# A change to a kernel

A Trainium2 kernel in raw Bass. Each change is traced through the code before it is run; then its result is given, and at the end why.

## The inputs

The reference program's inputs, by name, type and shape:

~~~text
x: float32 [32, 128, 2048]
cond_128: float32 [32, 128]
fside_S_0: float32 [128]
L0_cond_weight: float32 [128, 32, 9]
L0_cond_c_weight: float32 [128, 128]
L1_cond_W0: float32 [128, 128]
L1_cond_b0: float32 [128]
L1_cond_W1: float32 [128, 128]
L1_cond_b1: float32 [128]
L1_cond_W2: float32 [128, 8]
L1_cond_b2: float32 [8]
L1_cond_weight: float32 [8, 128, 128, 1]
L1_cond_bias_k: float32 [8, 128]
L2_cond_W0: float32 [128, 128]
L2_cond_b0: float32 [128]
L2_cond_W1: float32 [128, 128]
L2_cond_b1: float32 [128]
L2_cond_W2: float32 [128, 8]
L2_cond_b2: float32 [8]
L2_cond_weight: float32 [8, 128, 128, 1]
L2_cond_bias_k: float32 [8, 128]
L3_cond_weight: float32 [128, 32, 9]
L3_cond_c_weight: float32 [128, 128]
~~~

## The kernel

This version passes the check below. Parts that the changes do not touch are left out, as marked.

~~~python
from contextlib import ExitStack
import concourse.bass as bass
from concourse import mybir
F32 = mybir.dt.float32
F32R = mybir.dt.float32r
ALU = mybir.AluOpType
ACT = mybir.ActivationFunctionType
AX = mybir.AxisListType
N, C, L = 32, 128, 2048
G = 4
GC = C // G
TAPS, PAD = 9, 4
PH = C // GC
S = L // PH
SHIFTS = TAPS + PH - 1
TURNS = 3 * SHIFTS
K = 8
D = 128
DMA = 16
RELAY = G * DMA
SQ = 32
RUNS = 4
ATT = 2 * K
BIAS = 2 * G + 1
MIXED = K + 1
SAMPLES = N // G
PLANED = 2
def conditioned_residual_kernel(nc, x, cond, side, conv0_w, ctx0_w, mix1, mix2, conv3_w, ctx3_w, out):
    ctx = ExitStack()
    with ctx:
        def sb(name, shape, dt=F32):
            return ctx.enter_context(nc.sbuf_tensor(name, shape, dt))
        def sem(name):
            return ctx.enter_context(nc.semaphore(name))
        x_in = [sb(f"x_in{i}", [C, L]) for i in range(2)]
        x_planes = sb("x_planes", [C, PH, S])
        x_hi = [sb(f"x_hi{i}", [C, PH, S + 2], F32R) for i in range(2)]
        x_lo = [sb(f"x_lo{i}", [C, PH, S + 2], F32R) for i in range(2)]
        y_hi = sb("y_hi", [C, G, S], F32R)
        y_lo = sb("y_lo", [C, G, S], F32R)
        z_hi = sb("z_hi", [C, PH, S + 2], F32R)
        z_lo = sb("z_lo", [C, PH, S + 2], F32R)
        out_taps = sb("out_taps", [C, G, S])
        out_planes = sb("out_planes", [C, PH, S])
        out_sb = [sb(f"out_sb{i}", [C, L]) for i in range(2)]
        taps_hi = [sb(f"taps_hi{l}", [C, SHIFTS, C], F32R) for l in range(2)]
        taps_lo = [sb(f"taps_lo{l}", [C, SHIFTS, C], F32R) for l in range(2)]
        mix1_w = sb("mix1_w", [C, K, C])
# ... lines 49 to 58 left out
        bias_tab = sb("bias_tab", [C, N, BIAS])
# ... lines 60 to 95 left out
        ps = ctx.enter_context(nc.psum_tensor("ps", [C, 8, 512], F32))
# ... lines 97 to 147 left out
        halo_done = sem("halo_done")
        x0_halves = [sem(f"x0_half{h}") for h in range(2)]
        x_loaded = [sem(f"x_loaded{i}") for i in range(2)]
        x1_planed = sem("x1_planed")
        x_planed = sem("x_planed")
        x_hi_done = sem("x_hi_done")
        x_lo_done = sem("x_lo_done")
        conv0_done = sem("conv0_done")
        y_hi_done = sem("y_hi_done")
        y_lo_done = sem("y_lo_done")
        mats_step = sem("mats_step")
        prod_done = sem("prod_done")
        prod_summed = sem("prod_summed")
        prod_hi_done = sem("prod_hi_done")
        prod_lo_done = sem("prod_lo_done")
        mix_w_spread = [sem(f"mix_w_spread{i}") for i in range(2)]
        mix_done = sem("mix_done")
        z_hi_done = sem("z_hi_done")
        z_lo_done = sem("z_lo_done")
        conv3_done = sem("conv3_done")
        out_act = sem("out_act")
        out_dve = sem("out_dve")
        out_relaid = sem("out_relaid")
        out_woven = sem("out_woven")
        halves_woven = sem("halves_woven")
        last_conv_done = [sem(f"last_conv_done{h}") for h in range(2)]
# ... lines 174 to 179 left out
        def wait(eng, s, value):
            if not isinstance(value, int) or value > 0:
                eng.wait_ge(s, value)
        class Step:
            def __init__(self, half, parity):
                self.half, self.parity, self.i = half, parity, 2 * half + parity
            def has(self, d):
                return not isinstance(self.half, int) or 0 <= self.i + d < N
            def at(self, i):
                return isinstance(self.half, int) and self.i == i
            def par(self, d):
                return (self.parity + d) % 2
            def pair(self, d):
                return self.half + (self.parity + d) // 2
        LOOP = (2, (N - 4) // 2)
        ALL = [Step(i // 2, i % 2) for i in range(N + 1)]
        def bank(t, d):
            return G * t.par(d)
        def prod_at(t, d):
            if t.at(-d):
                return ps[:, 6:7, 384:512]
            if t.at(1 - d):
                return ps[:, 0:1, 0:C]
            return ps[:, bank(t, d - 1):bank(t, d - 1) + G, 0:C]
        def planes(buf, s):
            return buf[:, PH * s.start:PH * s.stop].rearrange("c (s p) -> c p s", p=PH)
        def half(h):
            return slice(h * S // 2, (h + 1) * S // 2)
        z_last = (x_hi[0], x_lo[0])
        def z_home(t, d):
            return z_last if t.at(N - 1 - d) else (z_hi, z_lo)
        HALF = S // 2
        last_taps = x_in[0][:, 0:2 * HALF].rearrange("c (g s) -> c g s", g=2)
        last_mid = x_in[1][:, :].rearrange("c (h g s) -> c h g s", h=2, g=G)
        last_out = x_planes[:, :, :].rearrange("c p s -> c (p s)").rearrange("c (h g s) -> c h g s", h=2, g=G)
        def blocks(mid):
            return mid.rearrange("c (p o b) -> c b o p", p=PH, o=SQ // PH)
        def columns_of(mid):
            return mid.rearrange("c (p r j) -> c j p r", p=PH, r=SQ)
        def positions(run):
            return run.rearrange("c (j s p) -> c j p s", s=SQ, p=PH)
        def last_bank(h):
            return G * (1 - h)
        def phase_columns(w, l, p):
            view = w[l][:, p:p + TAPS, :]
            return view[:, :, GC * p:GC * p + GC] if l == 0 else view[:, :, p:C:PH]
        def rows(r):
            return slice(GC * r, GC * r + GC)
        @block.sync
        def _(sp):
            def load_x(t, d):
                b = t.i + d
                if isinstance(b, int) and b - 2 < PLANED:
                    wait(sp, x_lo_done, b - 1)
                else:
                    sp.wait_ge(x_planed, b - 1 - PLANED)
                sp.dma_start(x_in[t.par(d)][:, :], x[b]).then_inc(x_loaded[t.par(d)], DMA)
            def relay_out(t, d, phases=range(PH)):
                b = t.i + d
                sp.wait_ge(out_act, 2 * (b + 1))
                sp.wait_ge(out_dve, 2 * (b + 1))
                wait(sp, out_woven, b)
                for p in phases:
                    sp.dma_start(out_planes[:, p, :], out_taps[p:C:PH, :, :]).then_inc(out_relaid, DMA)
            def store(t, d):
                b = t.i + d
                sp.wait_ge(out_woven, b + 1)
                sp.dma_start(out[b].rearrange("(g o) x -> o g x", g=G), out_sb[t.par(d)][:, :]).then_inc(out_stored[t.par(d)], DMA)
            def spread_mix_w(t, d, phases=range(PH)):
                b = t.i + d
                sp.wait_ge(prod_hi_done, b + 1)
                sp.wait_ge(prod_lo_done, b + 1)
                wait(sp, mix_done, PH * (b - 1))
                for p in phases:
                    sp.dma_start(mix_w[t.par(d)][rows(p), :, :, :].rearrange("o g h z -> o g (h z)").bitcast(F32),
                                 prod[:, :, :].rearrange("m h z -> m (h z)").bitcast(F32))\
                      .then_inc(mix_w_spread[t.par(d)], DMA)
            def one(t):
                if t.has(-2):
                    relay_out(t, -2)
                if t.has(3):
                    load_x(t, 3)
                if t.at(2):
                    spread_mix_w(t, 0)
                if t.has(-2):
                    store(t, -2)
                if t.has(1) and not t.at(1):
                    spread_mix_w(t, 1)
# ... lines 268 to 279 left out
            sp.dma_start(mix1_w[:, :, :], mix1[6].rearrange("k o i -> o k i")).then_inc(mix1_arrived, DMA)
            sp.dma_start(x_in[1][:, :], x[1]).then_inc(x_loaded[1], DMA)
            zero = Step(0, 0)
            spread_mix_w(zero, 0, range(2))
# ... lines 284 to 289 left out
            def store_group(h, g):
                if h == 0 and g >= 2:
                    sp.wait_ge(last_runs[h], g + 1)
                else:
                    sp.wait_ge(last_biased[h], g + 1)
                sp.dma_start(out[N - 1, rows(g), h * L // 2:(h + 1) * L // 2].rearrange("o (i x) -> o i x", i=RUNS),
                             last_out[:, h, g, :]).then_inc(out_stored[1], DMA)
            store_group(0, 2)
            store_group(0, 3)
# ... lines 299 to 308 left out
        def _(pool):
            def plane_x(t, d):
                b = t.i + d
                pool.wait_ge(x_loaded[t.par(d)], DMA * (t.pair(d) + t.par(d)))
                pool.wait_ge(x_lo_done, b)
                pool.wait_ge(x_hi_done, b)
                pool.tensor_copy(x_planes[:, :, :], planes(x_in[t.par(d)], slice(0, S))).then_inc(x_planed, 1)
            def weave_out(t, d):
                b = t.i + d
                pool.wait_ge(out_relaid, RELAY * (b + 1))
                if b + 3 < N:
                    pool.wait_ge(mats_step, 2 * K * (b + 4))
                wait(pool, out_stored[t.par(d)], DMA * t.pair(d))
                pool.tensor_copy(out_sb[t.par(d)][:, :].rearrange("c (s p) -> c p s", p=PH), out_planes[:, :, :])\
                    .then_inc(out_woven, 1)
            def first_planes(t, d):
                pool.wait_ge(x_loaded[t.par(d)], DMA * (t.pair(d) + t.par(d)))
                pool.wait_ge(x_hi_done, 2)
                pool.wait_ge(x_lo_done, 2)
                for h in range(2):
                    if h == 0:
                        pool.wait_ge(z_hi_done, 1)
                    else:
                        pool.wait_ge(y_hi_done, G + 1)
                        pool.wait_ge(prod_lo_done, 2)
                    last = pool.tensor_copy(x_planes[:, :, half(h)], planes(x_in[t.par(d)], half(h)))
                last.then_inc(x_planed, 1)
            def one(t):
                if t.has(1):
                    plane_x(t, 1)
                if t.has(-2):
                    weave_out(t, -2)
            pool.memset(y_hi[:, 0, :].bitcast(F32), 0.0).then_inc(zeros_done, 1)
            pool.memset(ident[:, :], 0.0).then_inc(ident_step, 1)
            pool.wait_ge(ident_step, 1)
            pool.affine_select(out=ident[:, :], in_=ident[:, :], compare_op=ALU.not_equal, fill=1.0, base=0,
                               pattern=[[-1, C]], channel_multiplier=1).then_inc(ident_step, 1)
            pool.memset(ones[:, :], 1.0).then_inc(ident_step, 1)
            for w in (taps_hi[0], taps_lo[0]):
                pool.memset(w[:, 0:PH - 1, :].bitcast(F32), 0.0).then_inc(taps_zeroed[0], 1)
                pool.memset(w[:, TAPS:SHIFTS, :].bitcast(F32), 0.0).then_inc(taps_zeroed[0], 1)
            for buf in x_hi + x_lo + [z_hi, z_lo]:
                pool.memset(buf[:, :, 0:S + 2:S + 1].bitcast(F32), 0.0).then_inc(halo_done, 1)
            pool.memset(key_pair[:, K:2 * K], 0.0).then_inc(key_zeroed, 1)
            pool.memset(att_block, 0.0).then_inc(att_padded, 1)
            for n, m in enumerate((mix1, mix2)):
                pool.dma_start(key_w[n], m[4]).then_inc(key_w_in, DMA)
                pool.dma_start(key_b[:, K * n:K * n + K], m[5].rearrange("(a k) -> a k", a=1)).then_inc(key_b_in, DMA)
            for l, m in enumerate((mix1, mix2)):
                pool.dma_start(bias_k[K * l:K * l + K, :], m[7]).then_inc(bias_k_in, DMA)
            first_planes(ALL[1], 1)
            for t in ALL[2:N]:
                one(t)
        HALOS = 6
        @block.scalar
        def _(act):
            def high_x(t, d):
                b, p = t.i + d, t.par(d)
                act.wait_ge(x_planed, b + 1 - PLANED)
                act.wait_ge(conv0_done, G * (b - 1))
                act.activation(x_hi[p][:, :, 1:S + 1], x_planes[:, :, :], ACT.Copy).then_inc(x_hi_done, 1)
            def plane_x1(h):
                act.wait_ge(x_loaded[1], DMA)
                act.activation(x_planes[:, :, half(h)], planes(x_in[1], half(h)), ACT.Copy).then_inc(x1_planed, 1)
            def high_x1():
                act.wait_ge(x1_planed, 2)
                act.activation(x_hi[1][:, :, 1:S + 1], x_planes[:, :, :], ACT.Copy).then_inc(x_hi_done, 1)
            def high_y(t):
                b = t.i
                for g in range(G):
                    act.wait_ge(conv0_done, G * b + g + 1)
                    act.activation(y_hi[:, g, :], ps[:, bank(t, 0) + g, :], ACT.Identity,
                                   bias=bias_tab[:, b, g:g + 1]).then_inc(y_hi_done, 1)
            def high_z(t):
                b = t.i
                if t.at(0):
                    act.wait_ge(bias_tab_done, 3)
                for h in range(2):
                    act.wait_ge(mix_done, PH * b + 2 * h + 2)
                    k = bank(t, 0) + 2 * h
                    act.activation(z_home(t, 0)[0][:, 2 * h:2 * h + 2, 1:S + 1], ps[:, k:k + 2, :], ACT.Identity,
                                   bias=bias_tab[:, b, 2 * G:BIAS]).then_inc(z_hi_done, 1)
            def evac_out(t, d):
                b = t.i + d
                wait(act, out_relaid, RELAY * b)
                for g in range(2):
                    act.wait_ge(conv3_done, G * b + g + 1)
                    act.activation(out_taps[:, g, :], ps[:, bank(t, d) + g, :], ACT.Identity,
                                   bias=bias_tab[:, b, G + g:G + g + 1]).then_inc(out_act, 1)
            def taps_high(l, p):
                act.wait_ge(taps_zeroed[l], 4)
                act.wait_ge(taps_raw_step[l], 2)
                act.activation(phase_columns(taps_hi, l, p), taps_raw[l][:, :, :], ACT.Copy)\
                   .then_inc(taps_hi_done[l], 1)
            def spread_first():
                act.wait_ge(prod_hi_done, 1)
                act.wait_ge(prod_lo_done, 1)
                for p in range(2, PH):
                    act.dma_start(mix_w[0][rows(p), :, :, :].rearrange("o g h z -> o g (h z)").bitcast(F32),
                                  prod[:, :, :].rearrange("m h z -> m (h z)").bitcast(F32))\
                       .then_inc(mix_w_spread[0], DMA)
            def gelus(m):
                act.wait_ge(hidden_psum, m + 1)
                act.wait_ge(mlp_cols_done, 1)
                for l in range(2):
                    o, h = hid[l][m], ps[:, 6, 64 + 32 * (2 * m + l):96 + 32 * (2 * m + l)]
                    if m == 1:
                        o = o.rearrange("c (a n) -> c a n", a=G)
                        h = h.rearrange("c (a n) -> c a n", a=1).to_broadcast([C, G, N])
                    act.activation(o, h, ACT.Gelu, bias=mlp_b[l][m]).then_inc(hidden_done, 1)
            def mix2_transposed(h):
                act.wait_ge(mix2T_psum, h + 1)
                act.activation(mix2_wT[:, 4 * h:4 * h + 4, :].rearrange("i k o -> i (k o)"), ps[:, 4 + h, :],
                               ACT.Copy).then_inc(mix2T_done, 1)
            def one(t):
                if t.has(0):
                    high_y(t)
                if t.has(1):
                    high_x(t, 1)
                if t.at(N - 1):
                    high_z(t)
                    evac_out(t, -1)
                else:
                    evac_out(t, -1)
                    high_z(t)
            def relay_last():
                act.wait_ge(out_act, 2 * (N - 1))
                act.wait_ge(out_dve, 2 * (N - 1))
                act.wait_ge(out_woven, N - 2)
                for p in range(2, PH):
                    act.dma_start(out_planes[:, p, :], out_taps[p:C:PH, :, :]).then_inc(out_relaid, DMA)
            def evac_last():
                for g in range(2, G):
                    act.wait_ge(last_conv_done[0], g + 1)
                    act.activation(last_taps[:, g - 2, :], ps[:, last_bank(0) + g, 0:HALF], ACT.Identity,
                                   bias=bias_tab[:, N - 1, G + g:G + g + 1]).then_inc(last_evac, 1)
            def bias_last():
                for g in range(G):
                    act.wait_ge(last_runs[1], g + 1)
                    o = last_out[:, 1, g, :]
                    act.activation(o, o, ACT.Identity, bias=bias_tab[:, N - 1, G + g:G + g + 1])\
                       .then_inc(last_biased[1], 1)
            def weave_half(h):
                if h == 0:
                    act.wait_ge(out_relaid, RELAY * (N - 1))
                    act.wait_ge(out_stored[0], DMA * (N // 2 - 1))
                o = out_sb[0][:, h * L // 2:(h + 1) * L // 2]
                act.activation(o.rearrange("c (s p) -> c p s", p=PH), out_planes[:, :, half(h)], ACT.Copy)\
                   .then_inc(halves_woven, 1)
            def store_woven():
                act.wait_ge(halves_woven, 2)
                act.dma_start(out[N - 2, :, L // 2:L].rearrange("(g o) x -> o g x", g=G), out_sb[0][:, L // 2:L])\
                   .then_inc(out_stored[0], DMA)
            def product_out(t, d):
                act.wait_ge(prod_lo_done, t.i + d)
                act.wait_ge(prod_done, G * (t.i + d + 1))
                act.activation(prod_sum[:, :], prod_at(t, d)[:, 0, :], ACT.Copy).then_inc(prod_summed, 1)
            act.dma_start(conv_in[0], conv0_w).then_inc(conv_w_in[0], DMA)
            act.dma_start(cond_in, cond).then_inc(cond_arrived, DMA)
# ... lines 468 to 480 left out
            for r in range(G):
                at = (GC + SAMPLES) * r
                act.activation(own_samples[rows(r), :], ident[rows(r), at:at + SAMPLES], ACT.Copy).then_inc(own_done, 1)
            act.wait_ge(condT_psum, 1)
            act.activation(condT, ps[:, 6, 0:N], ACT.Copy).then_inc(condT_done, 1)
            for p in range(PH):
                taps_high(0, p)
            act.wait_ge(mlp_cols_psum, 1)
            act.activation(mlp_col[:, N:N + 5], ps[:, 6, N:N + 5], ACT.Copy).then_inc(mlp_cols_done, 1)
            gelus(0)
            gelus(1)
            act.activation(soft[0:1, 57:58], ones[0:1, 0:1], ACT.Exp).then_inc(exp_tables, 1)
            act.wait_ge(max_done, 2)
            for l in range(2):
                act.activation(att_exp[:, l, :], ps[:, 6, 192 + K * l:192 + K * l + K], ACT.Exp,
                               bias=att_max[l], accum_out=att_sum[:, l:l + 1]).then_inc(exp_done, 1)
            act.wait_ge(ctxT_psum, 2)
            for l in range(2):
                act.activation(ctxT[l], ps[:, 7, 128 * l:128 * l + 128], ACT.Copy).then_inc(ctxT_done, 1)
            mix2_transposed(0)
            mix2_transposed(1)
            act.wait_ge(agg_psum, 1)
            act.activation(agg[:, :], ps[:, 6, 320:320 + N], ACT.Copy).then_inc(agg_done, 1)
            plane_x1(0)
            plane_x1(1)
            act.wait_ge(bias_psum, 1)
            for l in range(2):
                act.activation(bias_tab[:, :, G * l:G * l + G],
                               ps[:, 7, 128 * l:128 * l + 128].rearrange("c (g n) -> c n g", g=G), ACT.Copy)\
                   .then_inc(bias_tab_done, 1)
            high_x1()
            for p in range(2):
                taps_high(1, p)
            zero = Step(0, 0)
            act.wait_ge(mixed_psum, 1)
            act.activation(bias_tab[:, 0:N, 2 * G], ps[:, 5, 0:N], ACT.Copy).then_inc(bias_tab_done, 1)
            act.wait_ge(bias_tab_done, 3)
            spread_first()
            high_y(zero)
            for p in range(2, PH):
                taps_high(1, p)
            high_z(zero)
            product_out(zero, 1)
            for t in ALL[1:N]:
                one(t)
            relay_last()
            evac_last()
            weave_half(0)
            weave_half(1)
            store_woven()
# ... lines 531 to 533 left out
               .then_inc(out_stored[1], DMA)
        @block.vector
        def _(dve):
            def low_x(t, d):
                b, p = t.i + d, t.par(d)
                dve.wait_ge(x_hi_done, b + 1)
                dve.tensor_tensor(out=x_lo[p][:, :, 1:S + 1], in0=x_planes[:, :, :],
                                  in1=x_hi[p][:, :, 1:S + 1].bitcast(F32), op=ALU.subtract).then_inc(x_lo_done, 1)
            def low_direct(b, s, p, done=False):
                last = dve.tensor_tensor(out=x_lo[b][:, p, 1 + s.start:1 + s.stop], in0=planes(x_in[b], s)[:, p, :],
                                         in1=x_hi[b][:, p, 1 + s.start:1 + s.stop].bitcast(F32), op=ALU.subtract)
                if done:
                    last.then_inc(x_lo_done, 1)
            def low_y(t):
                b = t.i
                for g in range(G):
                    dve.wait_ge(y_hi_done, G * b + g + 1)
                    dve.scalar_tensor_tensor(out=y_lo[:, g, :], in0=ps[:, bank(t, 0) + g, :],
                                             scalar=bias_tab[:, b, g:g + 1],
                                             in1=y_hi[:, g, :].bitcast(F32), op0=ALU.add, op1=ALU.subtract)\
                       .then_inc(y_lo_done, 1)
            def low_z(t):
                b = t.i
                for h in range(2):
                    dve.wait_ge(z_hi_done, 2 * b + h + 1)
                    k = bank(t, 0) + 2 * h
                    dve.scalar_tensor_tensor(out=z_home(t, 0)[1][:, 2 * h:2 * h + 2, 1:S + 1], in0=ps[:, k:k + 2, :],
                                             scalar=bias_tab[:, b, 2 * G:BIAS],
                                             in1=z_home(t, 0)[0][:, 2 * h:2 * h + 2, 1:S + 1].bitcast(F32),
                                             op0=ALU.add, op1=ALU.subtract).then_inc(z_lo_done, 1)
            def evac_out(t, d):
                b = t.i + d
                wait(dve, out_relaid, RELAY * b)
                for g in range(2, G):
                    dve.wait_ge(conv3_done, G * b + g + 1)
                    dve.tensor_scalar(out_taps[:, g, :], ps[:, bank(t, d) + g, :],
                                      bias_tab[:, b, G + g:G + g + 1], None, ALU.add).then_inc(out_dve, 1)
            def mix_matrices(t, d, steps=range(K)):
                b = t.i + d
                wait(dve, prod_done, G * b)
                for k in steps:
                    if t.at(-d):
                        dve.wait_ge(mix2T_done, 1 + k // 4)
                    for l, (w, mat, acc) in enumerate(((mix1_w, mat1, acc1), (mix2_wT, mat2T, acc2))):
# ... lines 578 to 585 left out
                        dve.scalar_tensor_tensor(out=o, in0=inputs[0], scalar=att_tab[:, b, K * l + k:K * l + k + 1],
                                                 in1=inputs[1], op0=ALU.mult, op1=ALU.add).then_inc(mats_step, 1)
            def split_product(t, d):
                b = t.i + d
                dve.wait_ge(prod_done, G * (b + 1))
                wait(dve, mix_w_spread[t.par(d - 1)], RELAY * (t.pair(d - 1) + 1) if not (t.at(-d)) else 0)
                if not t.at(1 - d):
                    dve.tensor_reduce(out=prod_sum[:, :], in_=prod_at(t, d).rearrange("m r z -> m z r"), axis=AX.X,
                                      op=ALU.add).then_inc(prod_summed, 1)
                dve.wait_ge(prod_summed, b + 1)
                dve.tensor_copy(prod[:, 0, :], prod_sum[:, :]).then_inc(prod_hi_done, 1)
# ... lines 597 to 600 left out
            def turn_taps(l):
                dve.wait_ge(conv_w_in[l], DMA)
                dve.transpose(taps_raw[l][:, :, :], conv_in[l].rearrange("o c t -> o t c")).then_inc(taps_raw_step[l], 1)
                dve.wait_ge(fold_done, 1)
                dve.wait_ge(taps_raw_step[l], 1)
                dve.tensor_tensor(out=taps_raw[l][:, PAD, :], in0=taps_raw[l][:, PAD, :], in1=fold[:, :], op=ALU.add)\
                   .then_inc(taps_raw_step[l], 1)
            def taps_low(l, p):
                dve.wait_ge(taps_hi_done[l], p + 1)
                dve.tensor_tensor(out=phase_columns(taps_lo, l, p), in0=taps_raw[l][:, :, :],
                                  in1=phase_columns(taps_hi, l, p).bitcast(F32), op=ALU.subtract)\
                   .then_inc(taps_lo_done[l], 1)
            def one(t):
                if t.has(1):
                    mix_matrices(t, 1)
                if t.has(0):
                    low_y(t)
                if t.has(1):
                    split_product(t, 1)
                if t.has(1) and not t.at(2):
                    low_x(t, 1)
                if t.at(N - 1):
                    low_z(t)
                    evac_out(t, -1)
                else:
                    evac_out(t, -1)
                    if t.at(2):
                        low_x(t, 1)
                    low_z(t)
# ... lines 630 to 643 left out
            def bias_first_half():
                for g in range(2):
                    dve.wait_ge(last_runs[0], g + 1)
                    o = last_out[:, 0, g, :]
                    dve.tensor_scalar(o, o, bias_tab[:, N - 1, G + g:G + g + 1], None, ALU.add)\
                       .then_inc(last_biased[0], 1)
            def second(t):
                low_y(t)
                mix_matrices(t, 1)
                evac_out(t, -1)
                low_x(t, 1)
                low_z(t)
                split_product(t, 1)
            def ctx_columns(l):
                dve.scalar_tensor_tensor(
                    out=ctx_cols[l],
                    in0=ps[:, 7, 256 + N * l:256 + N * l + N].rearrange("c (a n) -> c a n", a=1).to_broadcast([C, G, N]),
                    scalar=side_col,
                    in1=of_group[:, :].rearrange("c (g a) -> c g a", a=1).to_broadcast([C, G, N]),
                    op0=ALU.add, op1=ALU.mult).then_inc(ctx_cols_done, 1)
            zero = Step(0, 0)
            dve.wait_ge(ident_step, 2)
            dve.tensor_reduce(out=fold[:, :], in_=ident[:, :].rearrange("c (g o) -> c o g", g=G), axis=AX.X, op=ALU.add)\
               .then_inc(fold_done, 1)
            dve.tensor_reduce(out=of_group[:, :], in_=ident[:, :].rearrange("c (g o) -> c g o", g=G), axis=AX.X,
                              op=ALU.add).then_inc(of_group_done, 1)
            for w in (taps_hi[1], taps_lo[1]):
                dve.memset(w[:, 0:PH - 1, :].bitcast(F32), 0.0).then_inc(taps_zeroed[1], 1)
                dve.memset(w[:, TAPS:SHIFTS, :].bitcast(F32), 0.0).then_inc(taps_zeroed[1], 1)
            turn_taps(0)
            dve.wait_ge(halo_done, HALOS)
            for h in range(2):
                dve.wait_ge(x0_halves[h], DMA)
                last = dve.tensor_copy(x_hi[0][:, :, 1 + half(h).start:1 + half(h).stop], planes(x_in[0], half(h)))
            last.then_inc(x_hi_done, 1)
            dve.wait_ge(taps_zeroed[0], 4)
            for p in range(PH):
                taps_low(0, p)
            turn_taps(1)
            dve.wait_ge(x_hi_done, 1)
            low_direct(0, half(0), slice(0, 1))
            low_direct(0, half(1), slice(0, 1))
# ... lines 686 to 704 left out
            low_direct(0, half(1), slice(1, 2))
            dve.wait_ge(att_tab_psum, G)
            dve.tensor_copy(att_tab[:, :, :].rearrange("c (r m) k -> c r (m k)", r=G),
                            ps[:, G:2 * G, 384:512]).then_inc(att_tab_done, 1)
            for p in range(2, PH):
                low_direct(0, half(0), slice(p, p + 1))
                low_direct(0, half(1), slice(p, p + 1), p == PH - 1)
                if p == 2:
                    dve.wait_ge(ctx_psum, 1)
                    dve.wait_ge(mlp_cols_done, 1)
                    dve.wait_ge(of_group_done, 1)
                    ctx_columns(0)
                    ctx_columns(1)
# ... lines 718 to 738 left out
            bias_first_half()
            turn_last(1)
        @block.tensor
        def _(pe):
            def conv_turns(first_bank, l, hi, lo, done, turns):
                for n in turns:
                    k, d = n // SHIFTS, n % SHIFTS
                    w, a = ((taps_hi[l], hi), (taps_lo[l], hi), (taps_hi[l], lo))[k]
                    for g in range(G):
                        tile = pe.matmul(ps[:, first_bank + g, :], w[rows(g), d, :],
                                         a[rows(g), d % PH, d // PH:d // PH + S], start=(n == 0), stop=(n == TURNS - 1))
                        if n == TURNS - 1:
                            tile.then_inc(done, 1)
            def conv0(t, turns=range(TURNS)):
                b = t.i
                if turns[0] == 0:
                    pe.wait_ge(x_hi_done, b + 1)
                    wait(pe, out_act, 2 * (b - 1))
                    wait(pe, out_dve, 2 * (b - 1))
                for low in (False, True):
                    part = [n for n in turns if (n >= 2 * SHIFTS) == low]
                    if low and part and part[0] == 2 * SHIFTS:
                        pe.wait_ge(x_lo_done, b + 1)
                    conv_turns(bank(t, 0), 0, x_hi[t.par(0)], x_lo[t.par(0)], conv0_done, part)
            def conv3(t, d, turns=range(TURNS)):
                b = t.i + d
                if turns[0] == 0:
                    pe.wait_ge(z_lo_done, 2 * (b + 1))
                    if t.at(1):
                        pe.wait_ge(taps_hi_done[1], PH)
                    if t.at(1) or t.at(2):
                        pe.wait_ge(prod_summed, b + 2)
                conv_turns(bank(t, d), 1, z_hi, z_lo, conv3_done, turns)
            def last_conv(h):
                if h == 0:
                    pe.wait_ge(z_lo_done, 2 * N)
                else:
                    pe.wait_ge(out_act, 2 * (N - 1))
                    pe.wait_ge(out_dve, 2 * (N - 1))
                for n in range(TURNS):
                    k, d = n // SHIFTS, n % SHIFTS
                    w, a = ((taps_hi[1], z_last[0]), (taps_lo[1], z_last[0]), (taps_hi[1], z_last[1]))[k]
                    s = d // PH + HALF * h
                    for g in range(G):
                        tile = pe.matmul(ps[:, last_bank(h) + g, 0:HALF], w[rows(g), d, :],
                                         a[rows(g), d % PH, s:s + HALF], start=(n == 0), stop=(n == TURNS - 1))
                        if n == TURNS - 1:
                            tile.then_inc(last_conv_done[h], 1)
            def product(t, d):
# ... lines 788 to 790 left out
                if t.at(-d) or t.at(1 - d):
                    if t.at(1 - d):
                        pe.wait_ge(z_lo_done, 1)
                    pe.matmul(at[:, 0, :], mat1[:, :], mat2T[:, :], start=True, stop=True).then_inc(prod_done, G)
                else:
                    if t.at(2 - d):
                        pe.wait_ge(z_lo_done, 2 * b)
                    else:
                        pe.wait_ge(y_lo_done, G * b)
# ... lines 800 to 802 left out
            def mix(t):
                b, w = t.i, mix_w[t.par(0)]
                pe.wait_ge(y_lo_done, G * (b + 1))
                pe.wait_ge(mix_w_spread[t.par(0)], RELAY * (t.half + 1))
                if t.has(1) and not (t.at(0) or t.at(1)):
                    pe.wait_ge(prod_summed, b + 2)
# ... lines 809 to 817 left out
            MID = TURNS // 2
            def one(t):
                if t.at(2):
                    conv0(t, range(20))
                    product(t, 0)
                    conv0(t, range(20, TURNS))
                elif t.has(0) and not t.at(1):
                    conv0(t)
                if t.at(1):
                    conv3(t, -1, range(SHIFTS))
                    pe.wait_ge(taps_lo_done[1], PH)
                    conv3(t, -1, range(SHIFTS, TURNS))
                    mix(t)
                    return
                mid = MID + 4 if t.at(2) else MID
                if t.has(-1):
                    conv3(t, -1, range(mid))
                if t.has(1):
                    product(t, 1)
                if t.at(N - 1):
                    mix(t)
                if t.has(-1):
                    conv3(t, -1, range(mid, TURNS))
                if t.has(0) and not t.at(N - 1):
                    mix(t)
            def mix2_transposes(h):
                pe.wait_ge(mix2_arrived, DMA)
                pe.wait_ge(att_tab_done, 1)
                for k in range(4):
                    last = pe.transpose(ps[:, 4 + h, 128 * k:128 * k + 128], mix2_in[:, 4 * h + k, :], ident[:, :])
                last.then_inc(mix2T_psum, 1)
            def mixed_bias(k):
                if k == 0:
                    pe.wait_ge(mixed_step, 1)
                    pe.wait_ge(mix2T_done, 2)
                    pe.wait_ge(attT_done, 1)
                    pe.wait_ge(bias_k_in, 2 * DMA)
                w, a = (mix2_wT[:, k, :], mixed_terms[:, k, :]) if k < K else (bias_k[:, :], attT_sb[0:ATT, :])
                last = pe.matmul(ps[:, 5, 0:N], w, a, start=(k == 0), stop=(k == MIXED - 1))
                if k == MIXED - 1:
                    last.then_inc(mixed_psum, 1)
            def contexts():
                pe.wait_ge(ctxT_done, 2)
                pe.wait_ge(att_tab_done, 1)
                for l in range(2):
                    last = pe.matmul(ps[:, 7, 256 + N * l:256 + N * l + N], ctxT[l], condT, start=True, stop=True)
                last.then_inc(ctx_psum, 1)
            def conv_biases():
                pe.wait_ge(ctx_cols_done, 2)
                pe.wait_ge(columns_done, 2)
                for l in range(2):
                    last = pe.matmul(ps[:, 7, 128 * l:128 * l + 128], columns[l],
                                     ctx_cols[l].rearrange("c g n -> c (g n)"), start=True, stop=True)
                last.then_inc(bias_psum, 1)
# ... lines 872 to 892 left out
            def spread_attention():
                pe.wait_ge(spread_done, 1)
                pe.wait_ge(ctxT_done, 2)
                for r in range(G):
                    pe.matmul(ps[:, G + r, 384:512], ones[rows(r), :], spread[rows(r), :, :].rearrange("n m k -> n (m k)"),
                              start=True, stop=True).then_inc(att_tab_psum, 1)
            def keep_busy(n, banks=range(G)):
                for i in range(n):
                    pe.matmul(ps[:, banks[i % len(banks)], :], y_hi[:, 0, 0:C], y_hi[:, 0, :], start=True, stop=True)
# ... lines 902 to 958 left out
_INS = ['x', 'cond_128', 'fside_S_0', 'L0_cond_weight', 'L0_cond_c_weight',
# ... lines 960 to 962 left out
def kernel(**inputs):
# ... lines 964 to 969 left out
    for name in _INS:
# ... lines 971 to 974 left out
        a[name] = nc.dram_tensor(f"in_{name}", v.shape, _mybir.dt.from_np(v.dtype), kind="ExternalInput").ap()
    out = nc.dram_tensor("out", (N, C, L), F32, kind="ExternalOutput").ap()
# ... lines 977 to 982 left out
~~~

## The check

Each version is built for the chip and then run in the instruction-level simulator with its race detector on. The run must end, and the outputs must be finite and agree with the reference within bounds. A version can fail by a data race, a semaphore race, a deadlock, NaN or inf, wrong values, a read of memory that it has not written, or a refusal by the build. The simulator fills memory that was never written with NaN and refuses most reads of bytes that still belong to an earlier tile.

## Change 1, to the kernel above

~~~diff
--- before.py
+++ after.py
@@ -12,8 +12,12 @@
 TAPS, PAD = 9, 4
 PH = C // GC
 S = L // PH
+BLK = 64
+ROWS = S // BLK
+ROW = (ROWS + 2) * BLK
 SHIFTS = TAPS + PH - 1
 TURNS = 3 * SHIFTS
+ORDER = [*range(PH, 2 * PH), *range(PH), *range(2 * PH, SHIFTS)]
 K = 8
 D = 128
 DMA = 16
@@ -33,13 +37,13 @@
         def sem(name):
             return ctx.enter_context(nc.semaphore(name))
         x_in = [sb(f"x_in{i}", [C, L]) for i in range(2)]
-        x_planes = sb("x_planes", [C, PH, S])
-        x_hi = [sb(f"x_hi{i}", [C, PH, S + 2], F32R) for i in range(2)]
-        x_lo = [sb(f"x_lo{i}", [C, PH, S + 2], F32R) for i in range(2)]
+        x_planes = sb("x_planes", [C, PH, ROWS + 2, BLK])
+        x_hi = [sb(f"x_hi{i}", [C, PH, ROWS + 2, BLK], F32R) for i in range(2)]
+        x_lo = [sb(f"x_lo{i}", [C, PH, ROWS + 2, BLK], F32R) for i in range(2)]
         y_hi = sb("y_hi", [C, G, S], F32R)
         y_lo = sb("y_lo", [C, G, S], F32R)
-        z_hi = sb("z_hi", [C, PH, S + 2], F32R)
-        z_lo = sb("z_lo", [C, PH, S + 2], F32R)
+        z_hi = sb("z_hi", [C, PH, ROWS + 2, BLK], F32R)
+        z_lo = sb("z_lo", [C, PH, ROWS + 2, BLK], F32R)
         out_taps = sb("out_taps", [C, G, S])
         out_planes = sb("out_planes", [C, PH, S])
         out_sb = [sb(f"out_sb{i}", [C, L]) for i in range(2)]
@@ -151,6 +155,7 @@
         x1_planed = sem("x1_planed")
         x_planed = sem("x_planed")
         x_hi_done = sem("x_hi_done")
+        x0_edges_done = sem("x0_edges_done")
         x_lo_done = sem("x_lo_done")
         conv0_done = sem("conv0_done")
         y_hi_done = sem("y_hi_done")
@@ -164,6 +169,8 @@
         mix_done = sem("mix_done")
         z_hi_done = sem("z_hi_done")
         z_lo_done = sem("z_lo_done")
+        z_edges_done = sem("z_edges_done")
+        z_last_edge_done = sem("z_last_edge_done")
         conv3_done = sem("conv3_done")
         out_act = sem("out_act")
         out_dve = sem("out_dve")
@@ -201,17 +208,27 @@
             if t.at(1 - d):
                 return ps[:, 0:1, 0:C]
             return ps[:, bank(t, d - 1):bank(t, d - 1) + G, 0:C]
-        def planes(buf, s):
-            return buf[:, PH * s.start:PH * s.stop].rearrange("c (s p) -> c p s", p=PH)
+        def natural(buf, s=slice(0, BLK)):
+            return buf[:, PH * ROWS * s.start:PH * ROWS * s.stop].rearrange("c (b a p) -> c p a b", p=PH, a=ROWS)
+        def inner(buf, p=slice(0, PH), s=slice(0, BLK)):
+            return buf[:, p, 1:ROWS + 1, s]
+        def edges(buf):
+            return (buf[:, :, 0, 1:BLK], buf[:, :, ROWS + 1, 0:BLK - 1])
+        def edge_sources(nat):
+            return (nat[:, :, ROWS - 1, 0:BLK - 1], nat[:, :, 0, 1:BLK])
+        def flat(buf):
+            return buf[:, :, :, :].rearrange("c p a b -> c p (a b)")
         def half(h):
-            return slice(h * S // 2, (h + 1) * S // 2)
-        z_last = (x_hi[0], x_lo[0])
-        def z_home(t, d):
-            return z_last if t.at(N - 1 - d) else (z_hi, z_lo)
+            return slice(h * BLK // 2, (h + 1) * BLK // 2)
+        z_last = (flat(x_hi[0])[:, :, 0:S + 2], flat(x_lo[0])[:, :, 0:S + 2])
+        def z_inner(t, d, k, p):
+            if t.at(N - 1 - d):
+                return z_last[k][:, p, 1:S + 1].rearrange("c (b a) -> c a b", a=ROWS)
+            return flat((z_hi, z_lo)[k])[:, p, BLK:BLK + S]
         HALF = S // 2
         last_taps = x_in[0][:, 0:2 * HALF].rearrange("c (g s) -> c g s", g=2)
         last_mid = x_in[1][:, :].rearrange("c (h g s) -> c h g s", h=2, g=G)
-        last_out = x_planes[:, :, :].rearrange("c p s -> c (p s)").rearrange("c (h g s) -> c h g s", h=2, g=G)
+        last_out = x_planes[:, :, :, :].rearrange("c p a b -> c (p a b)")[:, 0:L].rearrange("c (h g s) -> c h g s", h=2, g=G)
         def blocks(mid):
             return mid.rearrange("c (p o b) -> c b o p", p=PH, o=SQ // PH)
         def columns_of(mid):
@@ -312,14 +329,18 @@
                 pool.wait_ge(x_loaded[t.par(d)], DMA * (t.pair(d) + t.par(d)))
                 pool.wait_ge(x_lo_done, b)
                 pool.wait_ge(x_hi_done, b)
-                pool.tensor_copy(x_planes[:, :, :], planes(x_in[t.par(d)], slice(0, S))).then_inc(x_planed, 1)
+                nat = natural(x_in[t.par(d)])
+                pool.tensor_copy(inner(x_planes), nat)
+                for o, i in zip(edges(x_planes), edge_sources(nat)):
+                    last = pool.tensor_copy(o, i)
+                last.then_inc(x_planed, 1)
             def weave_out(t, d):
                 b = t.i + d
                 pool.wait_ge(out_relaid, RELAY * (b + 1))
                 if b + 3 < N:
                     pool.wait_ge(mats_step, 2 * K * (b + 4))
                 wait(pool, out_stored[t.par(d)], DMA * t.pair(d))
-                pool.tensor_copy(out_sb[t.par(d)][:, :].rearrange("c (s p) -> c p s", p=PH), out_planes[:, :, :])\
+                pool.tensor_copy(natural(out_sb[t.par(d)]), out_planes[:, :, :].rearrange("c p (a b) -> c p a b", a=ROWS))\
                     .then_inc(out_woven, 1)
             def first_planes(t, d):
                 pool.wait_ge(x_loaded[t.par(d)], DMA * (t.pair(d) + t.par(d)))
@@ -331,7 +352,9 @@
                     else:
                         pool.wait_ge(y_hi_done, G + 1)
                         pool.wait_ge(prod_lo_done, 2)
-                    last = pool.tensor_copy(x_planes[:, :, half(h)], planes(x_in[t.par(d)], half(h)))
+                    pool.tensor_copy(inner(x_planes, s=half(h)), natural(x_in[t.par(d)], half(h)))
+                for o, i in zip(edges(x_planes), edge_sources(natural(x_in[t.par(d)]))):
+                    last = pool.tensor_copy(o, i)
                 last.then_inc(x_planed, 1)
             def one(t):
                 if t.has(1):
@@ -347,8 +370,9 @@
             for w in (taps_hi[0], taps_lo[0]):
                 pool.memset(w[:, 0:PH - 1, :].bitcast(F32), 0.0).then_inc(taps_zeroed[0], 1)
                 pool.memset(w[:, TAPS:SHIFTS, :].bitcast(F32), 0.0).then_inc(taps_zeroed[0], 1)
-            for buf in x_hi + x_lo + [z_hi, z_lo]:
-                pool.memset(buf[:, :, 0:S + 2:S + 1].bitcast(F32), 0.0).then_inc(halo_done, 1)
+            for buf in (x_hi[0], x_lo[0], z_hi, z_lo, x_planes):
+                f = flat(buf)[:, :, 0:ROW:ROW - 1]
+                pool.memset(f if buf is x_planes else f.bitcast(F32), 0.0).then_inc(halo_done, 1)
             pool.memset(key_pair[:, K:2 * K], 0.0).then_inc(key_zeroed, 1)
             pool.memset(att_block, 0.0).then_inc(att_padded, 1)
             for n, m in enumerate((mix1, mix2)):
@@ -358,21 +382,29 @@
                 pool.dma_start(bias_k[K * l:K * l + K, :], m[7]).then_inc(bias_k_in, DMA)
             first_planes(ALL[1], 1)
             for t in ALL[2:N]:
+                if t.at(N - 1):
+                    pool.wait_ge(conv0_done, G * (N - 1))
+                    for z in z_last:
+                        pool.memset(z[:, :, S + 1:S + 2].bitcast(F32), 0.0).then_inc(z_last_edge_done, 1)
                 one(t)
-        HALOS = 6
+        HALOS = 5
         @block.scalar
         def _(act):
             def high_x(t, d):
                 b, p = t.i + d, t.par(d)
                 act.wait_ge(x_planed, b + 1 - PLANED)
                 act.wait_ge(conv0_done, G * (b - 1))
-                act.activation(x_hi[p][:, :, 1:S + 1], x_planes[:, :, :], ACT.Copy).then_inc(x_hi_done, 1)
+                act.activation(flat(x_hi[p]), flat(x_planes), ACT.Copy).then_inc(x_hi_done, 1)
             def plane_x1(h):
                 act.wait_ge(x_loaded[1], DMA)
-                act.activation(x_planes[:, :, half(h)], planes(x_in[1], half(h)), ACT.Copy).then_inc(x1_planed, 1)
+                act.activation(inner(x_planes, s=half(h)), natural(x_in[1], half(h)), ACT.Copy).then_inc(x1_planed, 1)
+            def plane_x1_edges():
+                for o, i in zip(edges(x_planes), edge_sources(natural(x_in[1]))):
+                    act.activation(o, i, ACT.Copy).then_inc(x1_planed, 1)
             def high_x1():
-                act.wait_ge(x1_planed, 2)
-                act.activation(x_hi[1][:, :, 1:S + 1], x_planes[:, :, :], ACT.Copy).then_inc(x_hi_done, 1)
+                act.wait_ge(x1_planed, 4)
+                act.wait_ge(halo_done, HALOS)
+                act.activation(flat(x_hi[1]), flat(x_planes), ACT.Copy).then_inc(x_hi_done, 1)
             def high_y(t):
                 b = t.i
                 for g in range(G):
@@ -386,8 +418,16 @@
                 for h in range(2):
                     act.wait_ge(mix_done, PH * b + 2 * h + 2)
                     k = bank(t, 0) + 2 * h
-                    act.activation(z_home(t, 0)[0][:, 2 * h:2 * h + 2, 1:S + 1], ps[:, k:k + 2, :], ACT.Identity,
-                                   bias=bias_tab[:, b, 2 * G:BIAS]).then_inc(z_hi_done, 1)
+                    for p in (range(2 * h, 2 * h + 2) if t.at(N - 1) else [slice(2 * h, 2 * h + 2)]):
+                        mixed = ps[:, k + p - 2 * h, :].rearrange("c (a b) -> c a b", a=ROWS) if t.at(N - 1) else ps[:, k:k + 2, :]
+                        last = act.activation(z_inner(t, 0, 0, p), mixed, ACT.Identity, bias=bias_tab[:, b, 2 * G:BIAS])
+                    last.then_inc(z_hi_done, 1)
+            def edges_z(t):
+                for z, done in ((z_hi, z_hi_done), (z_lo, z_lo_done)):
+                    act.wait_ge(done, 2 * (t.i + 1))
+                    for o, i in zip(edges(z), edge_sources(inner(z))):
+                        last = act.activation(o, i.bitcast(F32), ACT.Copy)
+                last.then_inc(z_edges_done, 1)
             def evac_out(t, d):
                 b = t.i + d
                 wait(act, out_relaid, RELAY * b)
@@ -431,6 +471,7 @@
                 else:
                     evac_out(t, -1)
                     high_z(t)
+                    edges_z(t)
             def relay_last():
                 act.wait_ge(out_act, 2 * (N - 1))
                 act.wait_ge(out_dve, 2 * (N - 1))
@@ -453,7 +494,8 @@
                     act.wait_ge(out_relaid, RELAY * (N - 1))
                     act.wait_ge(out_stored[0], DMA * (N // 2 - 1))
                 o = out_sb[0][:, h * L // 2:(h + 1) * L // 2]
-                act.activation(o.rearrange("c (s p) -> c p s", p=PH), out_planes[:, :, half(h)], ACT.Copy)\
+                act.activation(o.rearrange("c (b a p) -> c p a b", p=PH, a=ROWS),
+                               out_planes[:, :, :].rearrange("c p (a b) -> c p a b", a=ROWS)[:, :, :, half(h)], ACT.Copy)\
                    .then_inc(halves_woven, 1)
             def store_woven():
                 act.wait_ge(halves_woven, 2)
@@ -503,6 +545,7 @@
             act.activation(agg[:, :], ps[:, 6, 320:320 + N], ACT.Copy).then_inc(agg_done, 1)
             plane_x1(0)
             plane_x1(1)
+            plane_x1_edges()
             act.wait_ge(bias_psum, 1)
             for l in range(2):
                 act.activation(bias_tab[:, :, G * l:G * l + G],
@@ -521,6 +564,7 @@
                 taps_high(1, p)
             high_z(zero)
             product_out(zero, 1)
+            edges_z(zero)
             for t in ALL[1:N]:
                 one(t)
             relay_last()
@@ -537,13 +581,15 @@
             def low_x(t, d):
                 b, p = t.i + d, t.par(d)
                 dve.wait_ge(x_hi_done, b + 1)
-                dve.tensor_tensor(out=x_lo[p][:, :, 1:S + 1], in0=x_planes[:, :, :],
-                                  in1=x_hi[p][:, :, 1:S + 1].bitcast(F32), op=ALU.subtract).then_inc(x_lo_done, 1)
-            def low_direct(b, s, p, done=False):
-                last = dve.tensor_tensor(out=x_lo[b][:, p, 1 + s.start:1 + s.stop], in0=planes(x_in[b], s)[:, p, :],
-                                         in1=x_hi[b][:, p, 1 + s.start:1 + s.stop].bitcast(F32), op=ALU.subtract)
-                if done:
-                    last.then_inc(x_lo_done, 1)
+                dve.tensor_tensor(out=flat(x_lo[p]), in0=flat(x_planes),
+                                  in1=flat(x_hi[p]).bitcast(F32), op=ALU.subtract).then_inc(x_lo_done, 1)
+            def low_direct(b, s, p):
+                dve.tensor_tensor(out=inner(x_lo[b], p, s), in0=natural(x_in[b], s)[:, p, :, :],
+                                  in1=inner(x_hi[b], p, s).bitcast(F32), op=ALU.subtract)
+            def low_edges(b):
+                for o, i, hi in zip(edges(x_lo[b]), edge_sources(natural(x_in[b])), edges(x_hi[b])):
+                    last = dve.tensor_tensor(out=o, in0=i, in1=hi.bitcast(F32), op=ALU.subtract)
+                last.then_inc(x_lo_done, 1)
             def low_y(t):
                 b = t.i
                 for g in range(G):
@@ -557,10 +603,13 @@
                 for h in range(2):
                     dve.wait_ge(z_hi_done, 2 * b + h + 1)
                     k = bank(t, 0) + 2 * h
-                    dve.scalar_tensor_tensor(out=z_home(t, 0)[1][:, 2 * h:2 * h + 2, 1:S + 1], in0=ps[:, k:k + 2, :],
-                                             scalar=bias_tab[:, b, 2 * G:BIAS],
-                                             in1=z_home(t, 0)[0][:, 2 * h:2 * h + 2, 1:S + 1].bitcast(F32),
-                                             op0=ALU.add, op1=ALU.subtract).then_inc(z_lo_done, 1)
+                    for p in (range(2 * h, 2 * h + 2) if t.at(N - 1) else [slice(2 * h, 2 * h + 2)]):
+                        mixed = ps[:, k + p - 2 * h, :].rearrange("c (a b) -> c a b", a=ROWS) if t.at(N - 1) else ps[:, k:k + 2, :]
+                        last = dve.scalar_tensor_tensor(out=z_inner(t, 0, 1, p), in0=mixed,
+                                                        scalar=bias_tab[:, b, 2 * G:BIAS],
+                                                        in1=z_inner(t, 0, 0, p).bitcast(F32),
+                                                        op0=ALU.add, op1=ALU.subtract)
+                    last.then_inc(z_lo_done, 1)
             def evac_out(t, d):
                 b = t.i + d
                 wait(dve, out_relaid, RELAY * b)
@@ -674,8 +723,11 @@
             dve.wait_ge(halo_done, HALOS)
             for h in range(2):
                 dve.wait_ge(x0_halves[h], DMA)
-                last = dve.tensor_copy(x_hi[0][:, :, 1 + half(h).start:1 + half(h).stop], planes(x_in[0], half(h)))
+                last = dve.tensor_copy(inner(x_hi[0], s=half(h)), natural(x_in[0], half(h)))
             last.then_inc(x_hi_done, 1)
+            for o, i in zip(edges(x_hi[0]), edge_sources(natural(x_in[0]))):
+                last = dve.tensor_copy(o, i)
+            last.then_inc(x0_edges_done, 1)
             dve.wait_ge(taps_zeroed[0], 4)
             for p in range(PH):
                 taps_low(0, p)
@@ -708,7 +760,10 @@
                             ps[:, G:2 * G, 384:512]).then_inc(att_tab_done, 1)
             for p in range(2, PH):
                 low_direct(0, half(0), slice(p, p + 1))
-                low_direct(0, half(1), slice(p, p + 1), p == PH - 1)
+                low_direct(0, half(1), slice(p, p + 1))
+                if p == PH - 1:
+                    dve.wait_ge(x0_edges_done, 1)
+                    low_edges(0)
                 if p == 2:
                     dve.wait_ge(ctx_psum, 1)
                     dve.wait_ge(mlp_cols_done, 1)
@@ -742,11 +797,12 @@
         def _(pe):
             def conv_turns(first_bank, l, hi, lo, done, turns):
                 for n in turns:
-                    k, d = n // SHIFTS, n % SHIFTS
+                    k, d = n // SHIFTS, ORDER[n % SHIFTS]
                     w, a = ((taps_hi[l], hi), (taps_lo[l], hi), (taps_hi[l], lo))[k]
+                    c = BLK * (d // PH)
                     for g in range(G):
                         tile = pe.matmul(ps[:, first_bank + g, :], w[rows(g), d, :],
-                                         a[rows(g), d % PH, d // PH:d // PH + S], start=(n == 0), stop=(n == TURNS - 1))
+                                         flat(a)[rows(g), d % PH, c:c + S], start=(n == 0), stop=(n == TURNS - 1))
                         if n == TURNS - 1:
                             tile.then_inc(done, 1)
             def conv0(t, turns=range(TURNS)):
@@ -759,11 +815,16 @@
                     part = [n for n in turns if (n >= 2 * SHIFTS) == low]
                     if low and part and part[0] == 2 * SHIFTS:
                         pe.wait_ge(x_lo_done, b + 1)
+                    if t.at(0) and PH in part:
+                        conv_turns(bank(t, 0), 0, x_hi[0], x_lo[0], conv0_done, [n for n in part if n < PH])
+                        pe.wait_ge(x0_edges_done, 1)
+                        part = [n for n in part if n >= PH]
                     conv_turns(bank(t, 0), 0, x_hi[t.par(0)], x_lo[t.par(0)], conv0_done, part)
             def conv3(t, d, turns=range(TURNS)):
                 b = t.i + d
                 if turns[0] == 0:
                     pe.wait_ge(z_lo_done, 2 * (b + 1))
+                    pe.wait_ge(z_edges_done, b + 1)
                     if t.at(1):
                         pe.wait_ge(taps_hi_done[1], PH)
                     if t.at(1) or t.at(2):
@@ -772,6 +833,7 @@
             def last_conv(h):
                 if h == 0:
                     pe.wait_ge(z_lo_done, 2 * N)
+                    pe.wait_ge(z_last_edge_done, 2)
                 else:
                     pe.wait_ge(out_act, 2 * (N - 1))
                     pe.wait_ge(out_dve, 2 * (N - 1))
~~~

### Trace

1. Hunks in order.
 - Constants: BLK=64, ROWS=8, ROW=640, ORDER=[4..7, 0..3, 8..11].
 - Buffers x_planes, x_hi, x_lo, z_hi, z_lo become [C,4,10,64].
 - New semaphores x0_edges_done, z_edges_done, z_last_edge_done.
 - Helpers natural, inner, edges, edge_sources, flat, z_inner replace planes and z_home; z_last and last_out are re-viewed.
 - Pool: plane_x, first_planes and weave_out get the new order, plane_x and first_planes also edge copies; corner memsets cover five buffers; two late memsets on z_last.
 - ACT: high_x, plane_x1, plane_x1_edges, high_x1, high_z, edges_z, weave_half.
 - DVE: low_x, low_direct, low_edges, low_z, x_hi[0] copies plus edges.
 - PE: conv_turns, conv0 split at sample 0, conv3 and last_conv waits.

2. Is the permutation right? `"c (b a p) -> c p a b"` puts s=8b+a at row a+1, column b. Row 0 must hold s-1 of a=0, which is 8(b-1)+7. The edge pair gives row 0, columns 1..63 from row a=7, columns 0..62. Row 9, columns 0..62 takes a=0, columns 1..63. Corners left over are flat 0 and 639, exactly `0:ROW:ROW-1`. Conv reads `c:c+S` with c=0, 64, 128, so up to 640. That is shifts -1, 0, +1 and stays in bounds.

3. Are all corners written? x_hi[0], x_lo[0], z_hi, z_lo and x_planes get memsets: 5 increments, HALOS=5. x_hi[1] gets none, but `act.activation(flat(x_hi[1]), flat(x_planes), ACT.Copy)` writes all 640 per plane after `x1_planed` 4 (two halves, two edges) and `halo_done` 5. x_lo[1] is written whole by low_x, given that sample 1's call is low_x, which lies in lines left out. x_planes is full by then: inner, 63+63 edge elements, corners.

4. Sample 0. DVE waits HALOS and both halves, copies inner, increments x_hi_done, then copies edges and increments x0_edges_done. May PE read edges early? Turns n=0..3 use d=4..7, hence c=64, reading 64..575, which is inner only. Then `pe.wait_ge(x0_edges_done, 1)` precedes n>=4. The test `PH in part` works however the hidden caller cuts the turns, since the piece holding 4 waits. Low turns start at n=24 behind x_lo_done 1, whose increment moved to the last low_edges. The DVE read of edges it wrote itself is behind `dve.wait_ge(x0_edges_done, 1)`; inner reads are behind x_hi_done. The concurrent DVE edge write and PE inner read touch different bytes.

5. Could the tap order break a hidden partial wait on taps_hi_done[0]? The calling lines for sample 0 on PE are left out. d=4 needs all four phases where d=0 needed only phase 0. Printed lines show layer 1 waiting for PH before turn 0, and taps_lo for PH before n=12. Layer 0 stays unseen.

6. x_in reuse. load_x for b=2 waits x_lo_done 1, after the last x_in[0] reader low_edges. For b=3 it waits x_lo_done 2; low_x(1) waits x_hi_done 2, which follows x1_planed 4, so the ACT edge reads of x_in[1] are finished. From b=4 on, x_planed is raised by the last of Pool's copies. Each Q7 core takes instructions in order, and a completion needs all cores, so the earlier copies are covered. None of the Pool copies reads what another wrote.

7. x_planes, middle trip b=10: plane_x waits x_lo_done 10 and x_hi_done 10, so both readers of sample 9 are finished. high_x(10) waits conv0_done 36, meaning samples 0..8; x_hi[0] was last read for sample 8. Whole-buffer writes, edges and corners included, are therefore safe. low_x follows x_hi_done 11, so x_lo is safe also.

8. edges_z. Reads z_hi after z_hi_done 2(t+1), and z_lo after z_lo_done 2(t+1), which also covers the same-engine read after write. Could it overwrite edges that conv3(t-1) still reads? For t=1..30 PE issues all of conv3(t-1) before mix(t), matmuls complete in order, and high_z waited on mix_done. The next low_z(t+1) overwrites z_lo inner after z_hi_done 2(t+1)+1, raised by ACT after edges_z(t), and PE conv3(t) had already waited z_edges_done t+1. Both directions are ordered.

9. Does the new ACT stop cause a cycle? At t=0: high_z, product_out, edges_z, needing low_z(0). DVE's next need of what ACT issues after edges_z(0), low_y(1), follows low_z(0), whose call is hidden. At t=10: edges_z(10) needs low_z(10), which needs mix_done, split_product(11), low_x(11) and evac_out(9); ACT's high_x(11) and high_y(10) precede. PE at t=10 needs z_edges_done 10, raised at t=9. Last: conv3(30) needs 31, and edges_z ran for 0..30, exactly 31. No loop.

10. Last sample. high_z(31) uses integer p=0..3: `ps[:, k+p-2h, :]` selects banks k and k+1, as [C,8,64]. The target `"c (b a) -> c a b"` restores s=8b+a at 1+s. last_conv reads z_last up to 2+256+256=514, within the view. Flat 0 is still zero through the copied corner. Flat 513 held sample 30's data; Pool's memset waits `conv0_done, G*(N-1)`=124, meaning samples 0..30, and conv0(30) itself waited x_lo_done 31. PE waits z_last_edge_done 2. The memset at 513 and high_z at 1..512 are disjoint.

11. Does Pool's wait for 124 stall anything conv0(30) needs? conv0(30) needs out_act 58, i.e. evac_out(28), needing relay(27) and its out_woven 27. Pool already wove 28 at t=30 and planed 31. No cycle.

12. Output side. conv3 results are in (a b) order; relay keeps it; weave_out writes natural(out_sb) from `"c p (a b) -> c p a b"`. weave_half(h) takes b of 32h..32h+31, positions 1024h onward, matching the half stored. last_out takes 2048 of 2560 flat elements.

13. Operands. ACT, Pool and DVE copies use at most three free dims. low_direct's tensor_tensor has [C,1,8,32]; low_edges [C,4,63]; the last low_z [C,8,64] with one PSUM tensor input, the legal number per the Trainium skill's PSUM page. Pool touches no PSUM. fp32 PSUM reads are aligned. F32R outputs are produced by engine writes or by bitcast zero memsets; edge copies of already rounded values keep them.

14. Space grows by 6*2016+2048=14144 bytes per partition. Printed large buffers were 151744 bytes; the total cannot be formed because declarations are left out, but an estimate stays below the usable 208 KiB.

15. Weighing: no printed line gives a fault. Remaining doubt sits in hidden startup calls (step 5) and space. The riskiest access is ACT's edge write in z_hi/z_lo against conv3, closed by `pe.wait_ge(z_edges_done, b + 1)` and by mix(t) following conv3(t-1). The forecast is that the version passes.

Verdict before the run: it passes the check (chance of passing: 80 in 100).

### Result

The version passed the check. It also gave the right result on a Trainium2 chip.

## Why change 1 passed

A near version failed with a data race:

~~~text
PsumBankConflict: PSUM bank conflict (core 0): Activation READ(ps) and the earlier DVE READ(ps) both use PSUM bank 2, partitions 0-31, and nothing orders them: the earlier instruction is DVE instruction #80 and engine Activation is only synchronized with DVE instructions through #79.
[cut]
~~~

From that version to this one:

~~~diff
--- before.py
+++ after.py
@@ -424,11 +424,8 @@
                     last.then_inc(z_hi_done, 1)
             def edges_z(t):
-                b = t.i
-                mixed = ps[:, bank(t, 0):bank(t, 0) + G, :].rearrange("c p (a b) -> c p a b", a=ROWS)
-                for o, i in zip(edges(z_hi), edge_sources(mixed)):
-                    act.activation(o, i, ACT.Identity, bias=bias_tab[:, b, 2 * G:BIAS])
-                act.wait_ge(z_lo_done, 2 * (b + 1))
-                for o, i in zip(edges(z_lo), edge_sources(inner(z_lo))):
-                    last = act.activation(o, i.bitcast(F32), ACT.Copy)
+                for z, done in ((z_hi, z_hi_done), (z_lo, z_lo_done)):
+                    act.wait_ge(done, 2 * (t.i + 1))
+                    for o, i in zip(edges(z), edge_sources(inner(z))):
+                        last = act.activation(o, i.bitcast(F32), ACT.Copy)
                 last.then_inc(z_edges_done, 1)
             def evac_out(t, d):
~~~

The easiest place to break is `edges_z`, which ACT runs beside DVE's `low_z`. DVE reads the banks of `ps` that hold the mix result, and ACT fills the z halo rows at about the same time.

The passing version takes both halos from SBUF: `edge_sources(inner(z))`, behind `act.wait_ge(done, 2 * (t.i + 1))`. It touches no PSUM.

The near version built the `z_hi` edges from `mixed = ps[:, bank(t, 0):bank(t, 0) + G, :]` and placed `act.wait_ge(z_lo_done, 2 * (b + 1))` only after those reads.

The message names an ACT read and a DVE read of bank 2, with ACT ordered only through DVE #79. The pair is likely sample 0. There `product_out(zero, 1)` follows a product that waited `z_lo_done, 1`, so `low_z` half 0 is ordered. Half 1 reads `ps[:, k:k + 2, :]` with k=2 and is not. #79 and #80 fit those two halves.

The deciding rule comes from the message and the skill's PSUM page: two engines may not touch one bank and quadrant together, two reads included.

The halo writes are ordered against `conv3` by `z_edges_done` and by `mix` being issued after `conv3(t-1)`.

The trace in hindsight. Step 8 decided it: the `z_hi` edge reads wait for `z_hi_done` and the `z_lo` edge reads for `z_lo_done`, each at 2(t+1), and `conv3` waits for `z_edges_done`. It treated these as SBUF ordering and never said that the SBUF source keeps ACT off `ps` while `low_z` reads it, which is the near version's fault. The recounts hold: 124 for samples 0..30, 31 edge rounds, 514 elements, 14144 bytes. Steps 3, 5 and 9 rested partly on left-out startup calls, and step 14 on a space estimate. The pass settles the `taps_hi` order for `d=4`, the placement of the `low_z(0)` call and the space.

To carry over. When a change adds edge or halo copies on a second engine, check whether they read a PSUM bank that another engine still reads. In one quadrant, such a pair needs a wait even though neither writes, or an SBUF source instead.
